# Reordered last-pair tail with a separate bank for the second group's score transposes, and a two-part load of the input gate weights at setup

A Trainium2 kernel in raw Bass, reviewed for correctness before it was run.

## The reference

~~~python
import numpy as np
import jax
import jax.numpy as jnp
def _softmax(x, axis=-1):
    return jax.nn.softmax(x, axis=axis)
def _gelu(x):
    return jax.nn.gelu(x, approximate=True)
def _silu(x):
    return jax.nn.silu(x)
def _sigmoid(x):
    return jax.nn.sigmoid(x)
def _layernorm(x, axis=-1, eps=1e-5):
    m = jnp.mean(x, axis=axis, keepdims=True)
    v = jnp.var(x, axis=axis, keepdims=True)
    return (x - m) / jnp.sqrt(v + eps)
def _scatter_add(tgt, idx, src, axis=0):
    return tgt.at[idx].add(src)
def _segment_sum(src, seg, n):
    return jax.ops.segment_sum(src, seg, n)
kernel_name = 'mk_adj_preln_d2_adj_256_b60210'
def setup_inputs(seed: int = 0):
    np.random.seed(seed)
    _w = jnp.asarray
    def _rec_inputs():
        import jax
        import jax.numpy as jnp
        _gk = jax.random.key(seed)
        x = -0.0002928 + 1 * jax.random.normal(jax.random.fold_in(_gk, 1), (128, 128, 256), jnp.float32)
        _a = jax.random.bernoulli(jax.random.fold_in(_gk, 2), 0.125, (128, 128, 128))
        _a = jnp.logical_or(_a, jnp.swapaxes(_a, -1, -2))
        _a = jnp.logical_or(_a, jnp.eye(128, dtype=bool))
        adj = _a.astype(jnp.int32)
        return x, adj
    x, adj = _rec_inputs()
    def _L0_gnn_setup():
        import jax, jax.numpy as jnp
        import numpy as np
        OUT = 256
        NUM_LAYERS = 3
        def _gru_cell(inp, h, w_ih, w_hh, b_ih, b_hh):
            gi = inp @ w_ih.T + b_ih
            gh = h @ w_hh.T + b_hh
            i_r, i_z, i_n = jnp.split(gi, 3, axis=-1)
            h_r, h_z, h_n = jnp.split(gh, 3, axis=-1)
            r = jax.nn.sigmoid(i_r + h_r)
            z = jax.nn.sigmoid(i_z + h_z)
            n = jnp.tanh(i_n + r * h_n)
            return (1.0 - z) * n + z * h
        key = jax.random.key(seed)
        ks = jax.random.split(key, 8)
        B, N, D = (32, 512, 256)
        x = jax.random.normal(ks[0], (B, N, D), dtype=jnp.float32)
        adj = jax.random.randint(ks[1], (B, N, N), 0, 2, dtype=jnp.int32)
        s = 1.0 / np.sqrt(OUT)
        weight = jax.random.uniform(ks[2], (NUM_LAYERS, OUT, OUT), jnp.float32, -s, s)
        w_ih = jax.random.uniform(ks[3], (3 * OUT, OUT), jnp.float32, -s, s)
        w_hh = jax.random.uniform(ks[4], (3 * OUT, OUT), jnp.float32, -s, s)
        b_ih = jax.random.uniform(ks[5], (3 * OUT,), jnp.float32, -s, s)
        b_hh = jax.random.uniform(ks[6], (3 * OUT,), jnp.float32, -s, s)
        return {'x': x, 'adj': adj, 'weight': weight, 'w_ih': w_ih, 'w_hh': w_hh, 'b_ih': b_ih, 'b_hh': b_hh}
    _L0_gnn_all = _L0_gnn_setup()
    _L0_gnn_in = {k: v for k, v in _L0_gnn_all.items() if k in ('weight', 'w_ih', 'w_hh', 'b_ih', 'b_hh', )}
    del _L0_gnn_all
    def _L1_gnn_setup():
        import jax, jax.numpy as jnp
        import numpy as np
        B, N, F_IN, F_OUT = (8, 2048, 256, 256)
        ALPHA = 0.2
        key = jax.random.key(seed)
        k1, k2, k3, k4 = jax.random.split(key, 4)
        h = jax.random.normal(k1, (B, N, F_IN), dtype=jnp.float32)
        adj = jax.random.randint(k2, (B, N, N), 0, 2, dtype=jnp.int32)
        W = jax.random.normal(k3, (F_OUT, F_IN), dtype=jnp.float32) / np.sqrt(F_IN)
        a = jax.random.normal(k4, (1, 2 * F_OUT), dtype=jnp.float32) / np.sqrt(2 * F_OUT)
        return {'h': h, 'adj': adj, 'W': W, 'a': a}
    _L1_gnn_all = _L1_gnn_setup()
    _L1_gnn_in = {k: v for k, v in _L1_gnn_all.items() if k in ('W', 'a', )}
    del _L1_gnn_all
    return {
        "x": x,
        "adj": adj,
        "L0_gnn_weight": _L0_gnn_in["weight"],
        "L0_gnn_w_ih": _L0_gnn_in["w_ih"],
        "L0_gnn_w_hh": _L0_gnn_in["w_hh"],
        "L0_gnn_b_ih": _L0_gnn_in["b_ih"],
        "L0_gnn_b_hh": _L0_gnn_in["b_hh"],
        "L1_gnn_W": _L1_gnn_in["W"],
        "L1_gnn_a": _L1_gnn_in["a"],
    }
def reference(x, adj, L0_gnn_weight, L0_gnn_w_ih, L0_gnn_w_hh, L0_gnn_b_ih, L0_gnn_b_hh, L1_gnn_W, L1_gnn_a):
    import jax
    import jax.numpy as jnp
    def _L0_gnn_ref(x, adj, weight, w_ih, w_hh, b_ih, b_hh):
        import jax, jax.numpy as jnp
        import numpy as np
        OUT = 256
        NUM_LAYERS = 3
        def _gru_cell(inp, h, w_ih, w_hh, b_ih, b_hh):
            gi = inp @ w_ih.T + b_ih
            gh = h @ w_hh.T + b_hh
            i_r, i_z, i_n = jnp.split(gi, 3, axis=-1)
            h_r, h_z, h_n = jnp.split(gh, 3, axis=-1)
            r = jax.nn.sigmoid(i_r + h_r)
            z = jax.nn.sigmoid(i_z + h_z)
            n = jnp.tanh(i_n + r * h_n)
            return (1.0 - z) * n + z * h
        A = (adj != 0).astype(x.dtype)
        h = x
        L = weight.shape[0]
        for i in range(L):
            m = jnp.einsum('bnd,de->bne', h, weight[i])
            aggr = jnp.einsum('bst,bsd->btd', A, m)
            h = _gru_cell(aggr, h, w_ih, w_hh, b_ih, b_hh)
        return h
    def _L1_gnn_ref(h, adj, W, a):
        import jax, jax.numpy as jnp
        import numpy as np
        B, N, F_IN, F_OUT = (8, 2048, 256, 256)
        ALPHA = 0.2
        Wh = jnp.einsum('bnf,of->bno', h, W)
        Fo = Wh.shape[-1]
        a1 = a[0, :Fo]
        a2 = a[0, Fo:]
        s1 = Wh @ a1
        s2 = Wh @ a2
        e = jax.nn.leaky_relu(s1[:, :, None] + s2[:, None, :], negative_slope=ALPHA)
        mask = adj == 0
        e = jnp.where(mask, -jnp.inf, e)
        att = jax.nn.softmax(e, axis=-1)
        att = jnp.where(mask, 0.0, att)
        return jnp.einsum('bij,bjo->bio', att, Wh)
    h = jnp.maximum(_layernorm(x, axis=-1), 0.0)
    x = x + _L0_gnn_ref(h, adj, L0_gnn_weight, L0_gnn_w_ih, L0_gnn_w_hh, L0_gnn_b_ih, L0_gnn_b_hh)
    h = jnp.maximum(_layernorm(x, axis=-1), 0.0)
    x = x + _L1_gnn_ref(h, adj, L1_gnn_W, L1_gnn_a)
    return x
_drawn_inputs = setup_inputs
def setup_inputs(seed=0):
    import zlib
    import numpy as np
    out = dict(_drawn_inputs(seed))
    spreads = {}
    factors = {}
    for name, (base, spread) in spreads.items():
        noise = np.random.default_rng([zlib.crc32(name.encode()), seed]).standard_normal(out[name].shape)
        drawn = base * np.exp(spread * noise) if base else spread * noise
        out[name] = jnp.asarray(drawn.astype(out[name].dtype))
    for name, factor in factors.items():
        out[name] = (out[name] * factor).astype(out[name].dtype)
    return out
~~~

## The kernel before

This version passed the check below.

Parts that the change does not touch are left out, as marked.

~~~python
from contextlib import ExitStack
import concourse.bass as bass
from concourse import mybir
F32 = mybir.dt.float32
F32R = mybir.dt.float32r
F16 = mybir.dt.float16
I32 = mybir.dt.int32
ALU = mybir.AluOpType
ACT = mybir.ActivationFunctionType
AX_X = mybir.AxisListType.X
P = 128
D = 256
KC = D // P
GROUP = 4
T = GROUP * P
LAYERS = 3
GATES = 3 * KC
ALPHA = 0.2
EPS = 1e-5
MASKED = -1e30
HSCALE = 2048.0
PSCALE = 16384.0
STEPS = ("hn0", "r0", "in0", "z0", "hn1", "r1", "in1", "z1")
SIDE = {
# ... lines 25 to 67 left out
    (5, 3): [("residual", 0, 1, 0), ("attend", 1, 1, -1)],
    (5, 4): [("first_transpose", 0, 1, 1), ("update", 1, 2, 0, 0)],
    (5, 5): [("neighbours", 0, 0, 1, 1), ("stats_att", 0, 0)],
    (5, 6): [("apply_gnn", 1, 1)],
    (5, 7): [("split_gnn", 1, 1), ("apply_att", 0, 0)],
}
SETUP_SIDE = {
    9: [("stats_gnn", 0)],
    17: [("stats_gnn", 1), ("apply_gnn", 0), ("split_gnn", 0)],
    21: [("first_transpose", 0, 0)],
    22: [("neighbours", 0, 0)],
    23: [("first_transpose", 0, 1)],
    24: [("neighbours", 0, 1)],
}
HEAD = [("apply_gnn", 1), ("split_gnn", 1)]
LAST_SLOT_SIDE = {
    (5, 0): [("residual", 0, 0, 0), ("update", 0, 2, 1, 0)],
    (5, 1): [("gather", 1, 1, -1), ("attend", 1, 0, -1)],
    (5, 2): [("residual", 0, 1, 0), ("stats_att", 0, 0)],
    (5, 3): [("attend", 1, 1, -1)],
    (5, 4): [("update", 1, 2, 0, 0), ("apply_att", 0, 0)],
    (5, 5): [("split_att", 0, 0), ("dots", 0, 0, 0)],
    (5, 6): [("dots", 0, 1, 0)],
    (5, 7): [("scores", 0, 0)],
}
TAIL = [("update", 1, 2, 1), ("residual", 1, 0), ("softmax", 0), ("residual", 1, 1), ("stats_att", 1),
        ("probs_transpose", 0), ("gather", 0, 0), ("gather", 0, 1), ("apply_att", 1), ("attend", 0, 0),
        ("split_att", 1), ("dots", 1, 0), ("dots", 1, 1), ("scores", 1), ("softmax", 1),
        ("attend", 0, 1), ("probs_transpose", 1), ("gather", 1, 0), ("gather", 1, 1), ("attend", 1, 0),
        ("attend", 1, 1)]
def per_group(p, a):
    return p * 2 + a + 1
def per_chunk(p, a, c):
    return p * 4 + 2 * a + c + 1
def per_graph(p, a, b):
    return p * 8 + 4 * a + b + 1
def per_gate(p, a, layer, c):
    return p * 12 + 4 * layer + 2 * a + c + 1
def per_later_layer(p, a, layer, c):
    return p * 8 + 4 * (layer - 1) + 2 * a + c + 1
def per_load(p):
    return p * 16 + 16
def wait_reached(engine, semaphore, count):
    if not (isinstance(count, int) and count < 1):
        engine.wait_ge(semaphore, count)
def graph_blocks(nc, x, adj, weight, w_ih, w_hh, b_ih, b_hh, att_w, att_a, out):
    graphs = x.shape[0]
    pairs = graphs // (2 * GROUP)
    assert x.shape[1:] == (P, D) and weight.shape[0] == LAYERS and graphs == pairs * 2 * GROUP
    ctx = ExitStack()
    with ctx:
        def sb(name, shape, dtype):
            return ctx.enter_context(nc.sbuf_tensor(name, shape, dtype))
        def sem(name):
            return ctx.enter_context(nc.semaphore(name))
# ... lines 123 to 149 left out
        def bank(name):
            return ctx.enter_context(nc.psum_tensor(name, [P, 512], F32))
        nb_bank, t_bank = bank("nb_bank"), bank("t_bank")
        KINDS = ("gnn", "att")
# ... lines 154 to 162 left out
        LN_STEPS = 10
# ... lines 164 to 172 left out
        def exists(p):
            return not isinstance(p, int) or 0 <= p < pairs
        def load_gnn(sp, p, a):
            index = sp.snap(p * 2 + a)
            wait_reached(sp, relu_gnn_ready, per_group(p - 1, a))
            sp.dma_start(x_in[a][:], dram_group(x_v, index)).then_inc(x_in_loaded[a], 16)
            wait_reached(sp, adj_s_ready, per_group(p - 1, a))
            sp.dma_start(adj_in[a][:], dram_group(adj_v, index)).then_inc(adj_in_loaded[a], 16)
        def statistics(kind, source):
            for b in range(GROUP):
                last = nc.vector.bn_stats(stats[kind][:, b, :], source[:, b, :])
            last.then_inc(stats_ready[kind], 1)
        def stats_gnn(dve, p, a):
# ... lines 186 to 188 left out
            dve.wait_ge(adj_in_loaded[a], per_load(p))
            wait_reached(dve, nb_done, per_gate(p - 1, a, 2, 1))
            nc.vector.tensor_scalar(adj_s[a][:], adj_in[a][:], 0.0, 1.0 / HSCALE, ALU.not_equal,
                                    ALU.mult).then_inc(adj_s_ready, 1)
# ... lines 193 to 204 left out
        def apply_gnn(act, p, a):
            wait_reached(act, first_t_done, per_chunk(p, a, 0) - 1)
            wait_reached(act, first_h_lo_ready, per_group(p, a) - 1)
            act.wait_ge(ln_step["gnn"], per_group(p, a) * LN_STEPS)
            norm("gnn", x_in[a], relu_gnn, relu_gnn_ready)
            wait_reached(act, nb_done, per_gate(p - 1, a, 2, 1))
            act.wait_ge(relu_gnn_ready, per_group(p, a))
            for c in range(KC):
# ... lines 213 to 250 left out
        def first_transpose_pe(pe, p, a, c):
            pe.wait_ge(relu_gnn_ready, per_group(p, a))
            wait_reached(pe, first_ht_lo_ready, per_chunk(p, a, c) - 1)
            wait_reached(pe, x1_ready, per_chunk(p - 1, a, c))
            group_transposes(relu_gnn, lambda s, b: s[:, b, c * P:(c + 1) * P]).then_inc(first_t_done, 1)
        def neighbours_pe(pe, p, a, layer, c):
# ... lines 257 to 269 left out
        def first_transpose_act(act, p, a, c):
            act.wait_ge(first_t_done, per_chunk(p, a, c))
            nc.scalar.activation(ht[a][:, c, :], t_bank[:], ACT.Copy)
            nc.scalar.activation(ht_hi[0][a][:, c, :], t_bank[:], ACT.Copy).then_inc(first_ht_hi_ready, 1)
        def neighbours_act(act, p, a, layer, c):
            act.wait_ge(nb_done, per_gate(p, a, layer, c))
            nc.scalar.activation(nb_hi[a][:, c, :], nb_bank[:], ACT.Copy).then_inc(nb_hi_ready, 1)
        def low_part(lo, whole, hi, ready):
            nc.vector.tensor_tensor(lo, whole, hi.bitcast(F32), ALU.subtract).then_inc(ready, 1)
        def first_transpose_dve(dve, p, a, c):
            dve.wait_ge(first_ht_hi_ready, per_chunk(p, a, c))
            low_part(ht_lo[0][a][:, c, :], t_bank[:], ht_hi[0][a][:, c, :], first_ht_lo_ready)
        def neighbours_dve(dve, p, a, layer, c):
            dve.wait_ge(nb_hi_ready, per_gate(p, a, layer, c))
            low_part(nb_lo[a][:, c, :], nb_bank[:], nb_hi[a][:, c, :], nb_lo_ready)
        with ExitStack() as setup:
            def tmp(name, shape, dtype=F32):
                return setup.enter_context(nc.sbuf_tensor(name, shape, dtype))
            raw_ih = tmp("raw_ih", [P, GATES, D])
            raw_hh = tmp("raw_hh", [P, GATES, D])
            raw_w = tmp("raw_w", [P, LAYERS, KC, D])
            raw_att = tmp("raw_att", [P, KC, D])
            att_col = tmp("att_col", [P, 2, KC])
            ih_hi = tmp("ih_hi", [P, KC, 3 * D], F32R)
            ih_lo = tmp("ih_lo", [P, KC, 3 * D], F32R)
            w_hi = tmp("w_hi", [P, LAYERS, KC, D], F32R)
            w_lo = tmp("w_lo", [P, LAYERS, KC, D], F32R)
            banks = [setup.enter_context(nc.psum_tensor(f"setup_bank{i}", [P, 512], F32)) for i in range(4)]
            LOADS = ("ih", "w", "hh", "att", "col", "bih", "bhh")
            loaded = {what: setup.enter_context(nc.semaphore(f"{what}_loaded")) for what in LOADS}
            ident_ready = setup.enter_context(nc.semaphore("ident_ready"))
            bank_full = setup.enter_context(nc.semaphore("bank_full"))
            hi_ready = setup.enter_context(nc.semaphore("hi_ready"))
            bank_read = setup.enter_context(nc.semaphore("bank_read"))
            bias_step = setup.enter_context(nc.semaphore("bias_step"))
            COLS = (slice(0, 2 * D), slice(2 * D, 3 * D))
            HALF = (slice(0, 3 * P), slice(3 * P, 6 * P))
            fills = [("ih", k, half) for k in range(KC) for half in range(2)]
            fills += [("w", (layer, k), 0) for layer in range(LAYERS) for k in range(KC)]
            transposed = len(fills)
            fills += [("wi", (0, k), part) for k in range(KC) for part in range(2)]
            fills += [("hh", k, part) for k in range(KC) for part in range(2)]
            fills += [("wi", (1, k), part) for k in range(KC) for part in range(2)]
            fills += [("att", k, 0) for k in range(KC)] + [("col", 0, 0)]
            fills += [("wi", (2, k), part) for k in range(KC) for part in range(2)]
            def setup_order(fill, side):
                for n, (what, where, which) in enumerate(fills):
                    fill(n, what, where, which)
                    for stage, *group in SETUP_SIDE.get(n, ()):
                        if stage in side:
                            side[stage](0, *group)
            def split_target(what, where, which):
                if what == "ih":
                    return ih_hi[:, where, HALF[which]], ih_lo[:, where, HALF[which]], 1.0
                if what == "w":
                    layer, e = where
                    return w_hi[:, layer, e, :], w_lo[:, layer, e, :], 1.0
                if what == "hh":
                    return wh_hi[:, where, COLS[which]], wh_lo[:, where, COLS[which]], (0.5 if which else 1.0)
                if what == "att":
                    return wa_hi[:, where, :], wa_lo[:, where, :], 1.0
                if what == "col":
                    return c12[:, 0, :], c12[:, 1, :], 1.0
                layer, k = where
                return wi_hi[:, layer, k, COLS[which]], wi_lo[:, layer, k, COLS[which]], 1.0
            with nc.Block() as block:
                @block.sync
                def _(sp):
                    sp.dma_start(raw_ih[:], w_ih.rearrange("(c p) e -> p c e", p=P)).then_inc(loaded["ih"], 16)
                    sp.dma_start(raw_w[:], weight.rearrange("l (c p) e -> p l c e", p=P)).then_inc(loaded["w"], 16)
                    load_gnn(sp, 0, 0)
                    sp.dma_start(raw_hh[:], w_hh.rearrange("(c p) e -> p c e", p=P)).then_inc(loaded["hh"], 16)
                    load_gnn(sp, 0, 1)
                    sp.dma_start(raw_att[:], att_w.rearrange("(c p) f -> p c f", p=P)).then_inc(loaded["att"], 16)
                    with nc.allow_non_contiguous_dma(reason="small vectors, once"):
                        sp.dma_start(att_col[:], att_a.rearrange("o (w k p) -> p (o w) k", w=2, p=P)).then_inc(loaded["col"], 16)
                        sp.dma_start(bih[:], b_ih.rearrange("(c p) -> p c", p=P)).then_inc(loaded["bih"], 16)
                        sp.dma_start(bhh[:], b_hh.rearrange("(c p) -> p c", p=P)).then_inc(loaded["bhh"], 16)
                @block.gpsimd
                def _(pool):
                    nc.gpsimd.memset(ident[:], 0.0).then_inc(ident_ready, 1)
                    nc.gpsimd.memset(quarter, 0.25)
                    nc.gpsimd.memset(per_d, 1.0 / D)
                    nc.gpsimd.memset(eps, EPS)
                    nc.gpsimd.memset(minus_half, -0.5).then_inc(ident_ready, 1)
                    pool.wait_ge(ident_ready, 2)
                    nc.gpsimd.affine_select(out=ident[:], in_=ident[:], compare_op=ALU.not_equal, fill=1.0, base=0,
                                            pattern=[[-1, P]], channel_multiplier=1).then_inc(ident_ready, 1)
                    setup_order(lambda *fill: None, {
                        "stats_gnn": lambda p, a: norm_factors(pool, "gnn", p, a, relu_gnn_ready)})
                @block.tensor
                def _(pe):
                    def fill(n, what, where, which):
                        bank = banks[n % 4]
                        if what != "wi":
                            pe.wait_ge(loaded[what], 16)
                        if n >= 4:
                            pe.wait_ge(bank_read, n - 3)
                        if what == "ih":
                            for j in range(3):
                                last = nc.tensor.transpose(bank[:, j * P:(j + 1) * P],
                                                           raw_ih[:, 3 * which + j, where * P:(where + 1) * P], ident[:])
                        elif what == "w":
                            layer, e = where
                            for j in range(KC):
                                last = nc.tensor.transpose(bank[:, j * P:(j + 1) * P],
                                                           raw_w[:, layer, j, e * P:(e + 1) * P], ident[:])
                        elif what == "hh":
                            for j in range(4 if which == 0 else 2):
                                last = nc.tensor.transpose(bank[:, j * P:(j + 1) * P],
                                                           raw_hh[:, 4 * which + j, where * P:(where + 1) * P], ident[:])
                        elif what == "att":
                            for j in range(KC):
                                last = nc.tensor.transpose(bank[:, j * P:(j + 1) * P],
                                                           raw_att[:, j, where * P:(where + 1) * P], ident[:])
                        elif what == "col":
                            for i in range(2):
                                for j in range(KC):
# ... lines 388 to 412 left out
                def _(dve):
# ... lines 414 to 425 left out
                    for what in ("bih", "bhh"):
                        dve.wait_ge(loaded[what], 16)
                    nc.vector.tensor_tensor(b_rz[:], bih[:, 0:4], bhh[:, 0:4], ALU.add).then_inc(bias_step, 1)
                    dve.wait_ge(bias_step, 1)
                    nc.vector.tensor_scalar(b_rz[:], b_rz[:], 0.5, None, ALU.mult)
# ... lines 431 to 441 left out
        hn_b = [sb(f"hn_b{c}", [P, T], F32) for c in range(2)]
        tanh_r = [sb(f"tanh_r{c}", [P, T], F32) for c in range(2)]
        tanh_z = [sb(f"tanh_z{c}", [P, T], F32) for c in range(2)]
        n_pre = [sb(f"n_pre{c}", [P, T], F32) for c in range(2)]
        n_out = [sb(f"n_out{c}", [P, T], F32) for c in range(2)]
        diff = [sb(f"diff{c}", [P, T], F32) for c in range(2)]
        score = sb("score", [P, GROUP, P], F32)
        prob = sb("prob", [P, GROUP, P], F32)
        pt_hi = sb("pt_hi", [P, GROUP, P], F16)
        pt_lo = sb("pt_lo", [P, GROUP, P], F16)
        row_max = sb("row_max", [P, GROUP], F32)
        minus_max = sb("minus_max", [P, GROUP], F32)
        row_sum = sb("row_sum", [P, GROUP], F32)
        row_inv = sb("row_inv", [P, GROUP], F32)
        hn_bank, r_bank, in_bank, z_bank = bank("hn_bank"), bank("r_bank"), bank("in_bank"), bank("z_bank")
        w_bank, s_bank = bank("w_bank"), bank("s_bank")
        def after_gates(p):
            return isinstance(p, int) and p == pairs - 1
        def gather_bank(p, half):
            return r_bank if after_gates(p) and half == 1 else s_bank
        def attend_bank(p, half):
            return (z_bank, nb_bank)[half] if after_gates(p) else w_bank
        x_res_loaded = [sem(f"x_res_loaded{a}") for a in range(2)]
        adj_att_loaded = [sem(f"adj_att_loaded{a}") for a in range(2)]
        out_stored = [sem(f"out_stored{a}") for a in range(2)]
        hn_done, r_done, in_done, z_done = sem("hn_done"), sem("r_done"), sem("in_done"), sem("z_done")
        t_done, res_t_done = sem("t_done"), sem("res_t_done")
        gather_done, s2_done, probs_t_done, attend_done = (sem("gather_done"), sem("s2_done"), sem("probs_t_done"),
                                                       sem("attend_done"))
        hn_ready, tanh_r_ready, n_ready, tanh_z_ready = (sem("hn_ready"), sem("tanh_r_ready"), sem("n_ready"),
                                                         sem("tanh_z_ready"))
        ht_hi_ready = sem("ht_hi_ready")
        h_hi_ready = sem("h_hi_ready")
        relu_att_ready = sem("relu_att_ready")
        u_hi_ready, vt_hi_ready, prob_ready, pt_hi_ready = (sem("u_hi_ready"), sem("vt_hi_ready"),
                                                             sem("prob_ready"), sem("pt_hi_ready"))
        rn_ready, n_pre_ready, diff_ready, zdiff_ready, h_ready = (sem("rn_ready"), sem("n_pre_ready"),
                                                                   sem("diff_ready"), sem("zdiff_ready"),
                                                                   sem("h_ready"))
        ht_lo_ready = sem("ht_lo_ready")
        u_lo_ready, vt_lo_ready, pt_lo_ready = sem("u_lo_ready"), sem("vt_lo_ready"), sem("pt_lo_ready")
        dots_ready = sem("dots_ready")
        mask_ready, sum_ready, leaky_ready, masked_ready, max_ready, minus_max_ready = (
# ... lines 485 to 506 left out
        with nc.Block() as block:
            @block.sync
            def _(sp):
                def store(p, a):
                    index = sp.snap(p * 2 + a)
                    sp.wait_ge(out_ready, per_chunk(p, a, 1))
                    sp.dma_start(dram_group(out_v, index), x_res[a][:]).then_inc(out_stored[a], 16)
                def load_att(p, a):
                    index = sp.snap(p * 2 + a)
                    wait_reached(sp, out_stored[a], per_load(p - 1))
                    sp.dma_start(x_res[a][:], dram_group(x_v, index)).then_inc(x_res_loaded[a], 16)
                    wait_reached(sp, mask_ready, per_group(p - 1, a))
                    sp.dma_start(adj_att[a][:], dram_group(adj_v, index)).then_inc(adj_att_loaded[a], 16)
                def pair(p):
                    for a in range(2):
# ... lines 522 to 533 left out
                for a in range(2):
                    sp.wait_ge(out_stored[a], per_load(pairs - 1))
            @block.tensor
            def _(pe):
                def gate(p, a, layer, name, c):
# ... lines 539 to 545 left out
                    if name == "hn":
                        if c == 0 and layer == 0:
                            pe.wait_ge(first_ht_lo_ready, per_chunk(p, a, 1))
                        elif c == 0:
                            pe.wait_ge(ht_lo_ready, per_later_layer(p, a, layer, 1))
                        wait_reached(pe, hn_ready, n - 1)
                        products(hn_bank[:], from_h).then_inc(hn_done, 1)
                    elif name == "r":
                        wait_reached(pe, tanh_r_ready, n - 1)
                        products(r_bank[:], from_h, stop=False)
                        if c == 0:
                            pe.wait_ge(nb_lo_ready, per_gate(p, a, layer, 1))
                        products(r_bank[:], from_nb, start=False).then_inc(r_done, 1)
                    elif name == "in":
# ... lines 560 to 564 left out
                def columns_of(source, b):
                    return source[:, b * P:(b + 1) * P]
                def transpose(p, a, layer, c):
                    pe.wait_ge(h_ready, per_gate(p, a, layer - 1, c))
                    wait_reached(pe, h_lo_ready, per_later_layer(p, a, layer, c) - 1)
                    if layer == 1 and a == 0 and c == 0:
                        pe.wait_ge(first_ht_lo_ready, per_chunk(p, 1, 1))
                    group_transposes(ht[a][:, c, :], columns_of).then_inc(t_done, 1)
                def residual(p, a, c):
                    pe.wait_ge(h_ready, per_gate(p, a, LAYERS - 1, c))
                    wait_reached(pe, x1_ready, per_chunk(p, a, c) - 1)
                    if a == 0 and c == 0:
                        pe.wait_ge(h_lo_ready, per_later_layer(p, 1, 2, 1))
                    if exists(p + 1) and (a, c) != (0, 0):
                        before = (0, 0) if a == 0 else ((0, 1) if c == 0 else (1, 0))
                        pe.wait_ge(first_ht_lo_ready, per_chunk(p + 1, *before))
                    group_transposes(ht[a][:, c, :], columns_of).then_inc(res_t_done, 1)
                def scores(p, a):
                    pe.wait_ge(dots_ready, per_group(p, a))
                    wait_reached(pe, vt_lo_ready, per_chunk(p, a, 0) - 1)
                    for b in range(GROUP):
                        last = nc.tensor.transpose(s_bank[:, b * P:(b + 1) * P],
                                                   s12[a][:, b, 1:2].broadcast_to([P, P]), ident[:])
                    last.then_inc(s2_done, 1)
                def probs_transpose(p, a):
                    pe.wait_ge(prob_ready, per_group(p, a))
                    for b in range(GROUP):
                        last = nc.tensor.transpose(s_bank[:, b * P:(b + 1) * P], prob[:, b, :], ident[:])
                    last.then_inc(probs_t_done, 1)
                def gather(p, a, half):
                    n = per_chunk(p, a, half)
                    pe.wait_ge(u_lo_ready, per_group(p, a))
                    pe.wait_ge(pt_lo_ready, per_group(p, a))
                    if after_gates(p) and half == 1:
                        pe.wait_ge(tanh_r_ready, per_gate(p, 1, LAYERS - 1, 1))
                        if a == 1:
                            pe.wait_ge(vt_lo_ready, n - 2)
                    elif half == 1:
                        pe.wait_ge(vt_lo_ready, n - 1)
                    for k in range(KC):
                        for i in range(2):
                            b = 2 * half + i
                            target = gather_bank(p, half)[:, (2 * k + i) * P:(2 * k + i + 1) * P]
                            cols = slice(k * P, (k + 1) * P)
                            last = products(target, [(u_hi[a][:, b, cols], u_lo[a][:, b, cols],
                                                      pt_hi[:, b, :], pt_lo[:, b, :])])
                    last.then_inc(gather_done, 1)
                def attend(p, a, half):
                    n = per_chunk(p, a, half)
                    pe.wait_ge(vt_lo_ready, n)
                    if after_gates(p) and a == 0:
                        pe.wait_ge(tanh_z_ready, per_gate(p, 1, LAYERS - 1, 1))
                        pe.wait_ge(nb_lo_ready, per_gate(p, 1, LAYERS - 1, 1))
                    else:
                        wait_reached(pe, out_ready, n - 2 if after_gates(p) else n - 1)
                    for i in range(2):
                        nodes = slice((2 * half + i) * P, (2 * half + i + 1) * P)
# ... lines 622 to 629 left out
            def _(act):
                def gate(p, a, layer, name, c):
                    n = per_gate(p, a, layer, c)
                    if name == "hn":
                        act.wait_ge(hn_done, n)
                        wait_reached(act, rn_ready, n - 2)
                        nc.scalar.activation(hn_b[c][:], hn_bank[:], ACT.Identity,
                                             bias=b_hn[:, c:c + 1]).then_inc(hn_ready, 1)
                    elif name == "r":
                        act.wait_ge(r_done, n)
# ... lines 640 to 642 left out
                    elif name == "z":
                        act.wait_ge(n_pre_ready, n)
                        wait_reached(act, h_ready, n - 2)
                        nc.scalar.activation(n_out[c][:], n_pre[c][:], ACT.Tanh,
                                             bias=bih[:, 4 + c:5 + c]).then_inc(n_ready, 1)
                        act.wait_ge(z_done, n)
                        wait_reached(act, zdiff_ready, n - 2)
                        nc.scalar.activation(tanh_z[c][:], z_bank[:], ACT.Tanh, bias=b_rz[:, 2 + c:3 + c],
                                             scale=0.5).then_inc(tanh_z_ready, 1)
                def split_state(p, a, layer, c):
                    act.wait_ge(h_ready, per_gate(p, a, layer - 1, c))
                    nc.scalar.activation(ht_hi[layer % 2][a][:, c, :], ht[a][:, c, :],
                                         ACT.Copy).then_inc(ht_hi_ready, 1)
                def apply_att(p, a):
                    wait_reached(act, u_lo_ready, per_group(p, a) - 1)
                    wait_reached(act, dots_ready, per_group(p, a) - 1)
                    act.wait_ge(ln_step["att"], per_group(p, a) * LN_STEPS)
                    norm("att", x_res[a], relu_att, relu_att_ready)
                def split_att(p, a):
                    wait_reached(act, gather_done, per_chunk(p, 0, 0) - 1)
                    act.wait_ge(relu_att_ready, per_group(p, a))
                    nc.scalar.activation(u_hi[a][:], relu_att[:], ACT.Copy, scale=HSCALE).then_inc(u_hi_ready, 1)
                def transpose(p, a, layer, c):
                    act.wait_ge(t_done, per_later_layer(p, a, layer, c))
                    nc.scalar.activation(h_hi[a][:, c].rearrange("p b t -> p (b t)"), t_bank[:], ACT.Copy,
                                         scale=HSCALE).then_inc(h_hi_ready, 1)
                def softmax(p, a):
                    act.wait_ge(minus_max_ready, per_group(p, a))
                    wait_reached(act, probs_t_done, per_group(p, a) - 1)
# ... lines 672 to 674 left out
                    last.then_inc(prob_ready, 1)
                def probs_transpose(p, a):
                    act.wait_ge(probs_t_done, per_group(p, a))
                    wait_reached(act, gather_done, per_chunk(p, a, 0) - 1)
                    nc.scalar.activation(pt_hi[:].rearrange("p b t -> p (b t)"), s_bank[:], ACT.Copy,
                                         scale=PSCALE).then_inc(pt_hi_ready, 1)
                def gather(p, a, half):
                    act.wait_ge(gather_done, per_chunk(p, a, half))
                    wait_reached(act, attend_done, per_chunk(p, a, 0) - 1)
                    nc.scalar.activation(vt_hi[:, :, 2 * P * half:2 * P * (half + 1)],
                                         gather_bank(p, half)[:].rearrange("p (k t) -> p k t", k=KC), ACT.Copy,
# ... lines 686 to 693 left out
            def _(dve):
                def gate(p, a, layer, name, c):
                    n = per_gate(p, a, layer, c)
                    if name == "r":
                        dve.wait_ge(hn_ready, n)
                        dve.wait_ge(tanh_r_ready, n)
                        wait_reached(dve, n_ready, n - 2)
                        nc.vector.scalar_tensor_tensor(n_pre[c][:], tanh_r[c][:], 1.0, hn_b[c][:], ALU.add,
                                                       ALU.mult).then_inc(rn_ready, 1)
                    elif name == "in":
                        dve.wait_ge(rn_ready, n)
                        dve.wait_ge(in_done, n)
                        nc.vector.tensor_tensor(n_pre[c][:], n_pre[c][:], in_bank[:], ALU.add).then_inc(n_pre_ready, 1)
                def update(p, a, layer, c):
                    n = per_gate(p, a, layer, c)
                    dve.wait_ge(n_ready, n)
# ... lines 710 to 718 left out
                def split_state(p, a, layer, c):
                    q = layer % 2
                    dve.wait_ge(ht_hi_ready, per_later_layer(p, a, layer, c))
                    low_part(ht_lo[q][a][:, c, :], ht[a][:, c, :], ht_hi[q][a][:, c, :], ht_lo_ready)
                def stats_att(p, a):
                    dve.wait_ge(x1_ready, per_chunk(p, a, 1))
                    wait_reached(dve, ln_step["att"], (per_group(p, a) - 1) * LN_STEPS)
                    statistics("att", x_res[a])
                def transpose(p, a, layer, c):
                    dve.wait_ge(h_hi_ready, per_later_layer(p, a, layer, c))
                    nc.vector.scalar_tensor_tensor(h_lo[a][:, c].rearrange("p b t -> p (b t)"), t_bank[:], HSCALE,
                                                   h_hi[a][:, c].rearrange("p b t -> p (b t)"), ALU.mult,
                                                   ALU.subtract).then_inc(h_lo_ready, 1)
                def residual(p, a, c):
                    dve.wait_ge(x_res_loaded[a], per_load(p))
                    dve.wait_ge(res_t_done, per_chunk(p, a, c))
                    part = x_res[a][:, :, c * P:(c + 1) * P]
                    nc.vector.tensor_tensor(part, part, t_bank[:].rearrange("p (b t) -> p b t", b=GROUP),
                                            ALU.add).then_inc(x1_ready, 1)
                def split_att(p, a):
                    dve.wait_ge(u_hi_ready, per_group(p, a))
                    wait_reached(dve, gather_done, per_chunk(p, 0, 0) - 1)
                    nc.vector.scalar_tensor_tensor(u_lo[a][:], relu_att[:], HSCALE, u_hi[a][:], ALU.mult,
                                                   ALU.subtract).then_inc(u_lo_ready, 1)
                def dots(p, a, half):
                    for b in (2 * half, 2 * half + 1):
                        for i in range(2):
                            last = nc.vector.tensor_tensor_reduce(dot_terms[:, b, i, :], relu_att[:, b, :],
                                                                  c12[:, i, :], 1.0, 0.0, ALU.mult, ALU.add,
                                                                  s12[a][:, b, i:i + 1])
                    if half == 1:
                        last.then_inc(dots_ready, 1)
                def scores(p, a):
                    n = per_group(p, a)
                    dve.wait_ge(adj_att_loaded[a], per_load(p))
                    wait_reached(dve, probs_t_done, n - 1)
                    nc.vector.tensor_scalar(prob[:], adj_att[a][:], 0.0, MASKED, ALU.is_equal,
                                            ALU.mult).then_inc(mask_ready, 1)
                    dve.wait_ge(s2_done, n)
                    wait_reached(dve, prob_ready, n - 1)
                    nc.vector.tensor_tensor(score[:], s_bank[:].rearrange("p (b t) -> p b t", b=GROUP),
                                            s12[a][:, :, 0:1].broadcast_to([P, GROUP, P]),
                                            ALU.add).then_inc(sum_ready, 1)
                    dve.wait_ge(sum_ready, n)
                    nc.vector.scalar_tensor_tensor(score[:], score[:], ALPHA, score[:], ALU.mult,
                                                   ALU.max).then_inc(leaky_ready, 1)
                    dve.wait_ge(leaky_ready, n)
                    dve.wait_ge(mask_ready, n)
                    nc.vector.tensor_tensor(score[:], score[:], prob[:], ALU.add).then_inc(masked_ready, 1)
                    dve.wait_ge(masked_ready, n)
                    nc.vector.tensor_reduce(row_max[:], score[:], AX_X, ALU.max).then_inc(max_ready, 1)
                    dve.wait_ge(max_ready, n)
                    nc.vector.tensor_scalar(minus_max[:], row_max[:], -1.0, None, ALU.mult).then_inc(minus_max_ready, 1)
                def probs_transpose(p, a):
                    n = per_group(p, a)
                    dve.wait_ge(prob_ready, n)
                    nc.vector.reciprocal(row_inv[:], row_sum[:]).then_inc(inv_ready, 1)
                    dve.wait_ge(inv_ready, n)
                    nc.vector.scalar_tensor_tensor(row_scale[a][:], row_max[:], 0.5 * MASKED, row_inv[:], ALU.is_gt,
                                                   ALU.mult).then_inc(row_scale_ready, 1)
                    dve.wait_ge(pt_hi_ready, n)
                    nc.vector.scalar_tensor_tensor(pt_lo[:].rearrange("p b t -> p (b t)"), s_bank[:], PSCALE,
                                                   pt_hi[:].rearrange("p b t -> p (b t)"), ALU.mult,
                                                   ALU.subtract).then_inc(pt_lo_ready, 1)
                def gather(p, a, half):
                    dve.wait_ge(vt_hi_ready, per_chunk(p, a, half))
                    part = slice(2 * P * half, 2 * P * (half + 1))
                    nc.vector.scalar_tensor_tensor(vt_lo[:, :, part],
                                                   gather_bank(p, half)[:].rearrange("p (k t) -> p k t", k=KC),
                                                   1.0 / (HSCALE * PSCALE), vt_hi[:, :, part].bitcast(F32),
                                                   ALU.mult, ALU.subtract).then_inc(vt_lo_ready, 1)
                def attend(p, a, half):
                    dve.wait_ge(attend_done, per_chunk(p, a, half))
                    dve.wait_ge(row_scale_ready, per_group(p, a))
                    for i in range(2):
# ... lines 794 to 811 left out
_INS = ["x", "adj", "L0_gnn_weight", "L0_gnn_w_ih", "L0_gnn_w_hh", "L0_gnn_b_ih", "L0_gnn_b_hh", "L1_gnn_W",
        "L1_gnn_a"]
def kernel(**inputs):
# ... lines 815 to 820 left out
    for name in _INS:
        a = _np.ascontiguousarray(inputs[name])
        arrays[f"in_{name}_dram"] = a
        args.append(nc.dram_tensor(f"in_{name}_dram", a.shape, _mybir.dt.from_np(a.dtype), kind="ExternalInput").ap())
    out = nc.dram_tensor("out_dram", inputs["x"].shape, _mybir.dt.float32, kind="ExternalOutput").ap()
# ... lines 826 to 829 left out
~~~

## The change

The change shortens the two ends of the kernel. At setup, `w_ih` arrives in two DMAs, so the transposes of its first three row blocks start before the rest has landed. At the end, the last pair's attention work is reordered so that group 1's normalisation, split, dots and scores overlap group 0's softmax and gather. Group 1's score transposes use the now idle `hn_bank`, so they need not wait for `s_bank`.

~~~diff
--- before.py
+++ after.py
@@ -87,15 +87,14 @@
     (5, 3): [("attend", 1, 1, -1)],
     (5, 4): [("update", 1, 2, 0, 0), ("apply_att", 0, 0)],
     (5, 5): [("split_att", 0, 0), ("dots", 0, 0, 0)],
     (5, 6): [("dots", 0, 1, 0)],
-    (5, 7): [("scores", 0, 0)],
 }
-TAIL = [("update", 1, 2, 1), ("residual", 1, 0), ("softmax", 0), ("residual", 1, 1), ("stats_att", 1),
-        ("probs_transpose", 0), ("gather", 0, 0), ("gather", 0, 1), ("apply_att", 1), ("attend", 0, 0),
-        ("split_att", 1), ("dots", 1, 0), ("dots", 1, 1), ("scores", 1), ("softmax", 1),
-        ("attend", 0, 1), ("probs_transpose", 1), ("gather", 1, 0), ("gather", 1, 1), ("attend", 1, 0),
-        ("attend", 1, 1)]
+TAIL = [("update", 1, 2, 1), ("residual", 1, 0), ("residual", 1, 1), ("stats_att", 1), ("scores", 0),
+        ("apply_att", 1), ("split_att", 1), ("softmax", 0), ("dots", 1, 0), ("dots", 1, 1),
+        ("probs_transpose", 0), ("scores", 1), ("gather", 0, 0), ("gather", 0, 1), ("softmax", 1),
+        ("attend", 0, 0), ("attend", 0, 1), ("probs_transpose", 1), ("gather", 1, 0), ("gather", 1, 1),
+        ("attend", 1, 0), ("attend", 1, 1)]
 def per_group(p, a):
     return p * 2 + a + 1
 def per_chunk(p, a, c):
     return p * 4 + 2 * a + c + 1
@@ -294,18 +293,18 @@
             ih_lo = tmp("ih_lo", [P, KC, 3 * D], F32R)
             w_hi = tmp("w_hi", [P, LAYERS, KC, D], F32R)
             w_lo = tmp("w_lo", [P, LAYERS, KC, D], F32R)
             banks = [setup.enter_context(nc.psum_tensor(f"setup_bank{i}", [P, 512], F32)) for i in range(4)]
-            LOADS = ("ih", "w", "hh", "att", "col", "bih", "bhh")
+            LOADS = ("ih", "ih_tail", "w", "hh", "att", "col", "bih", "bhh")
             loaded = {what: setup.enter_context(nc.semaphore(f"{what}_loaded")) for what in LOADS}
             ident_ready = setup.enter_context(nc.semaphore("ident_ready"))
             bank_full = setup.enter_context(nc.semaphore("bank_full"))
             hi_ready = setup.enter_context(nc.semaphore("hi_ready"))
             bank_read = setup.enter_context(nc.semaphore("bank_read"))
             bias_step = setup.enter_context(nc.semaphore("bias_step"))
             COLS = (slice(0, 2 * D), slice(2 * D, 3 * D))
             HALF = (slice(0, 3 * P), slice(3 * P, 6 * P))
-            fills = [("ih", k, half) for k in range(KC) for half in range(2)]
+            fills = [("ih", k, half) for half in range(2) for k in range(KC)]
             fills += [("w", (layer, k), 0) for layer in range(LAYERS) for k in range(KC)]
             transposed = len(fills)
             fills += [("wi", (0, k), part) for k in range(KC) for part in range(2)]
             fills += [("hh", k, part) for k in range(KC) for part in range(2)]
@@ -334,9 +333,12 @@
                 return wi_hi[:, layer, k, COLS[which]], wi_lo[:, layer, k, COLS[which]], 1.0
             with nc.Block() as block:
                 @block.sync
                 def _(sp):
-                    sp.dma_start(raw_ih[:], w_ih.rearrange("(c p) e -> p c e", p=P)).then_inc(loaded["ih"], 16)
+                    ih_v = w_ih.rearrange("(c p) e -> p c e", p=P)
+                    for half in range(2):
+                        sp.dma_start(raw_ih[:, 3 * half:3 * half + 3], ih_v[:, 3 * half:3 * half + 3]).then_inc(
+                            loaded["ih_tail" if half else "ih"], 16)
                     sp.dma_start(raw_w[:], weight.rearrange("l (c p) e -> p l c e", p=P)).then_inc(loaded["w"], 16)
                     load_gnn(sp, 0, 0)
                     sp.dma_start(raw_hh[:], w_hh.rearrange("(c p) e -> p c e", p=P)).then_inc(loaded["hh"], 16)
                     load_gnn(sp, 0, 1)
@@ -361,9 +363,9 @@
                 def _(pe):
                     def fill(n, what, where, which):
                         bank = banks[n % 4]
                         if what != "wi":
-                            pe.wait_ge(loaded[what], 16)
+                            pe.wait_ge(loaded["ih_tail" if what == "ih" and which else what], 16)
                         if n >= 4:
                             pe.wait_ge(bank_read, n - 3)
                         if what == "ih":
                             for j in range(3):
@@ -456,8 +458,10 @@
         hn_bank, r_bank, in_bank, z_bank = bank("hn_bank"), bank("r_bank"), bank("in_bank"), bank("z_bank")
         w_bank, s_bank = bank("w_bank"), bank("s_bank")
         def after_gates(p):
             return isinstance(p, int) and p == pairs - 1
+        def scores_bank(p, a):
+            return hn_bank if after_gates(p) and a == 1 else s_bank
         def gather_bank(p, half):
             return r_bank if after_gates(p) and half == 1 else s_bank
         def attend_bank(p, half):
             return (z_bank, nb_bank)[half] if after_gates(p) else w_bank
@@ -580,11 +584,14 @@
                         pe.wait_ge(first_ht_lo_ready, per_chunk(p + 1, *before))
                     group_transposes(ht[a][:, c, :], columns_of).then_inc(res_t_done, 1)
                 def scores(p, a):
                     pe.wait_ge(dots_ready, per_group(p, a))
-                    wait_reached(pe, vt_lo_ready, per_chunk(p, a, 0) - 1)
+                    if after_gates(p) and a == 1:
+                        pe.wait_ge(hn_ready, per_gate(p, 1, LAYERS - 1, 1))
+                    else:
+                        wait_reached(pe, vt_lo_ready, per_chunk(p, a, 0) - 1)
                     for b in range(GROUP):
-                        last = nc.tensor.transpose(s_bank[:, b * P:(b + 1) * P],
+                        last = nc.tensor.transpose(scores_bank(p, a)[:, b * P:(b + 1) * P],
                                                    s12[a][:, b, 1:2].broadcast_to([P, P]), ident[:])
                     last.then_inc(s2_done, 1)
                 def probs_transpose(p, a):
                     pe.wait_ge(prob_ready, per_group(p, a))
@@ -755,9 +762,9 @@
                     nc.vector.tensor_scalar(prob[:], adj_att[a][:], 0.0, MASKED, ALU.is_equal,
                                             ALU.mult).then_inc(mask_ready, 1)
                     dve.wait_ge(s2_done, n)
                     wait_reached(dve, prob_ready, n - 1)
-                    nc.vector.tensor_tensor(score[:], s_bank[:].rearrange("p (b t) -> p b t", b=GROUP),
+                    nc.vector.tensor_tensor(score[:], scores_bank(p, a)[:].rearrange("p (b t) -> p b t", b=GROUP),
                                             s12[a][:, :, 0:1].broadcast_to([P, GROUP, P]),
                                             ALU.add).then_inc(sum_ready, 1)
                     dve.wait_ge(sum_ready, n)
                     nc.vector.scalar_tensor_tensor(score[:], score[:], ALPHA, score[:], ALU.mult,
~~~

## The check

The check is the build for the chip, then a run in the instruction-level simulator with its race detector on. The run must end, and the outputs must be finite and agree with the reference within bounds. The ways it can end:

A. it passes
B. a data race: two accesses to the same memory (SBUF, PSUM or DRAM) that nothing orders, a PSUM bank conflict among them
C. a semaphore race: a wait that different increments can meet, or an increment or clear that is not ordered with a wait and can change what the wait sees
D. deadlock or hang: instructions wait on each other for ever, whether the build finds the cycle, the simulator stops, or the run times out
E. NaN or inf turns up in an output or on the way
F. wrong values: finite, but they differ from the reference by more than the check allows
G. a read of memory that was never written or still holds another tile's data, or an access out of bounds
H. the build refuses the kernel: no space, an operand or instruction that the hardware rules do not allow, or a check of the builder such as low-precision accumulation
I. the chip stops the program with an error

## The review, before the run

The tail is traced with `p = pairs - 1 = 15`, on the reading that every engine walks the one `TAIL` list.

**`s_bank`.** This is the first risk, because PE `scores(1)` no longer waits on `vt_lo_ready`.
- That wait used to protect group 0's gather result from `probs_transpose(1)`, which itself waits only on `prob_ready`.
- PE now runs `attend(0,0)` and `attend(0,1)` before `probs_transpose(1)`, and both begin with `pe.wait_ge(vt_lo_ready, n)`. The DVE and ACT reads of `s_bank` are therefore complete.
- Earlier uses are also ordered. `probs_transpose(0)` follows `prob_ready`, which follows the DVE score read. `gather(0,0)` waits on `pt_lo_ready`.

**`hn_bank`.**
- Its last gate reader is ACT, which increments `hn_ready`. `per_gate(15, 1, 2, 1)` is 192, exactly the last gate's count.
- DVE reads the score transposes after `s2_done`. PE and DVE both choose the bank through `scores_bank(p, a)`. Nothing uses the bank afterwards.

**`prob`, `score`, `minus_max`.** DVE `scores(1)` waits on `probs_t_done` at n-1 before writing the mask. It waits on `prob_ready` at n-1 before overwriting `score` and, later, `minus_max`. ACT `softmax(1)` waits on `minus_max_ready`, which covers DVE's mask read.

**`row_max`, `row_sum`.** DVE runs `probs_transpose(0)` before `scores(1)`. With DVE's own waits in `scores(1)` on `sum_ready`, `leaky_ready` and `masked_ready`, its reciprocal and `row_scale` reads therefore precede the new `row_max`. They also precede `minus_max_ready(1)`, which gates ACT's new `row_sum`.

**`relu_att`, `u_hi`, `u_lo`, `s12`.**
- `apply_att(1)` waits for group 0's `u_lo_ready` and `dots_ready`, both produced in slot 5.
- `split_att(1)` now comes before gather 0, but writes only index 1 of the split buffers. It waits for the previous pair's gathers.
- `dots(1)` follows DVE's `u_hi_ready` wait and, besides `dot_terms`, writes only `s12[1]`.

**`pt_*`, `vt_*`, output banks.** `pt_hi` waits for `gather_done` of (0,1). `vt_hi` for group 1 waits for `attend_done` of (0,1). `gather(1,1)` waits on `vt_lo_ready` at n-2 for `r_bank`. The `z_bank` and `nb_bank` waits on `out_ready` at n-2 still name the same group's half.

**Deadlock.** Every wait points to an earlier item or to a producer within the same item:
- scores 0 → softmax 0 → probs_transpose 0 → scores 1
- dots 1 → scores 1 → softmax 1 → probs_transpose 1

Counts such as `dots_ready`, `s2_done` and `prob_ready` still rise in group order, because group 0 precedes group 1 in dots, scores and softmax alike.

**Setup.**
- The first DMA fills blocks 0–2 and the second fills blocks 3–5. The fill reads `3 * which + j` and waits on `ih_tail` exactly when `which` is 1.
- Each load semaphore receives one increment of 16.
- The fill reorder swaps only n=1 and n=2. `split_target` uses the tuple, and `transposed` stays 10. `SETUP_SIDE` starts at 9, so it is unaffected.
- The two destination slices are disjoint and their last dimension is contiguous.

**Space and numerics.** There is no new PSUM bank and one more setup semaphore. The arithmetic is unchanged.

**Least trusted place.** The dispatcher that consults `LAST_SLOT_SIDE` is not shown, and key `(5, 7)` has been deleted.
- If the table replaces `SIDE` for that slot with `.get(..., ())`, as `SETUP_SIDE` is read, the step is simply empty.
- If it is merged over `SIDE`, the old `(5, 7)` entry returns. `apply_att(15, 0)` would then run twice, rewriting `relu_att` beside `dots` and adding an extra `relu_att_ready`. That would be a race.
- Direct indexing would fail the build. Replacement looks likelier, since the old table covered the whole slot.

Chances: A 84%, B 7%, C 1%, D 3%, E 0.5%, F 2%, G 0.5%, H 1.5%, I 0.5%.

Forecast: A

## The result

The version passed the check.

## An earlier try

An earlier version of this change deadlocked:

~~~text
DeadlockException: Deadlock detected!
simulate(): machine quiescent with 13 timeline(s) still parked — deadlock:
  core 0 I-3141: parked on DeviceAcquire { device: Engine { engine: PE, component: WAIT_STAGE }, role: OTHER, parts: DeviceParts { mask: 65535, mode: 0 } }
  core 0 I-3141: parked on SemWait { wait: SyncWait { sync_type: semaphore, id: 167, ant_name: Some("vt_lo_ready"), wait_mode: sem_ge_imm, wait_value: Some(62), wait_reg: None }, receive_overhead_ns: 29 }
  core 0 I-3142: parked on DeviceAcquire { device: Engine { engine: PE, component: WAIT_STAGE }, role: OTHER, parts: DeviceParts { mask: 65535, mode: 0 } }
  core 0 I-3143: parked on DeviceAcquire { device: Engine { engine: PE, component: WAIT_STAGE }, role: OTHER, parts: DeviceParts { mask: 65535, mode: 0 } }
  core 0 I-3144: parked on DeviceAcquire { device: Engine { engine: PE, component: WAIT_STAGE }, role: OTHER, parts: DeviceParts { mask: 65535, mode: 0 } }
  core 0 I-3146: parked on DeviceAcquire { device: Engine { engine: PE, component: WAIT_STAGE }, role: OTHER, parts: DeviceParts { mask: 65535, mode: 0 } }
[cut]
~~~

From that version to this one:

~~~diff
--- before.py
+++ after.py
@@ -453,18 +453,20 @@
         pt_lo = sb("pt_lo", [P, GROUP, P], F16)
         row_max = sb("row_max", [P, GROUP], F32)
         minus_max = sb("minus_max", [P, GROUP], F32)
         row_sum = sb("row_sum", [P, GROUP], F32)
         row_inv = sb("row_inv", [P, GROUP], F32)
         hn_bank, r_bank, in_bank, z_bank = bank("hn_bank"), bank("r_bank"), bank("in_bank"), bank("z_bank")
         w_bank, s_bank = bank("w_bank"), bank("s_bank")
         def after_gates(p):
             return isinstance(p, int) and p == pairs - 1
+        def scores_bank(p, a):
+            return hn_bank if after_gates(p) and a == 1 else s_bank
         def gather_bank(p, half):
             return r_bank if after_gates(p) and half == 1 else s_bank
         def attend_bank(p, half):
             return (z_bank, nb_bank)[half] if after_gates(p) else w_bank
         x_res_loaded = [sem(f"x_res_loaded{a}") for a in range(2)]
         adj_att_loaded = [sem(f"adj_att_loaded{a}") for a in range(2)]
         out_stored = [sem(f"out_stored{a}") for a in range(2)]
         hn_done, r_done, in_done, z_done = sem("hn_done"), sem("r_done"), sem("in_done"), sem("z_done")
         t_done, res_t_done = sem("t_done"), sem("res_t_done")
@@ -577,21 +579,24 @@
                     wait_reached(pe, x1_ready, per_chunk(p, a, c) - 1)
                     if a == 0 and c == 0:
                         pe.wait_ge(h_lo_ready, per_later_layer(p, 1, 2, 1))
                     if exists(p + 1) and (a, c) != (0, 0):
                         before = (0, 0) if a == 0 else ((0, 1) if c == 0 else (1, 0))
                         pe.wait_ge(first_ht_lo_ready, per_chunk(p + 1, *before))
                     group_transposes(ht[a][:, c, :], columns_of).then_inc(res_t_done, 1)
                 def scores(p, a):
                     pe.wait_ge(dots_ready, per_group(p, a))
-                    wait_reached(pe, vt_lo_ready, per_chunk(p, a, 0) - 1)
+                    if after_gates(p) and a == 1:
+                        pe.wait_ge(hn_ready, per_gate(p, 1, LAYERS - 1, 1))
+                    else:
+                        wait_reached(pe, vt_lo_ready, per_chunk(p, a, 0) - 1)
                     for b in range(GROUP):
-                        last = nc.tensor.transpose(s_bank[:, b * P:(b + 1) * P],
+                        last = nc.tensor.transpose(scores_bank(p, a)[:, b * P:(b + 1) * P],
                                                    s12[a][:, b, 1:2].broadcast_to([P, P]), ident[:])
                     last.then_inc(s2_done, 1)
                 def probs_transpose(p, a):
                     pe.wait_ge(prob_ready, per_group(p, a))
                     for b in range(GROUP):
                         last = nc.tensor.transpose(s_bank[:, b * P:(b + 1) * P], prob[:, b, :], ident[:])
                     last.then_inc(probs_t_done, 1)
                 def gather(p, a, half):
                     n = per_chunk(p, a, half)
@@ -752,19 +757,19 @@
                         last.then_inc(dots_ready, 1)
                 def scores(p, a):
                     n = per_group(p, a)
                     dve.wait_ge(adj_att_loaded[a], per_load(p))
                     wait_reached(dve, probs_t_done, n - 1)
                     nc.vector.tensor_scalar(prob[:], adj_att[a][:], 0.0, MASKED, ALU.is_equal,
                                             ALU.mult).then_inc(mask_ready, 1)
                     dve.wait_ge(s2_done, n)
                     wait_reached(dve, prob_ready, n - 1)
-                    nc.vector.tensor_tensor(score[:], s_bank[:].rearrange("p (b t) -> p b t", b=GROUP),
+                    nc.vector.tensor_tensor(score[:], scores_bank(p, a)[:].rearrange("p (b t) -> p b t", b=GROUP),
                                             s12[a][:, :, 0:1].broadcast_to([P, GROUP, P]),
                                             ALU.add).then_inc(sum_ready, 1)
                     dve.wait_ge(sum_ready, n)
                     nc.vector.scalar_tensor_tensor(score[:], score[:], ALPHA, score[:], ALU.mult,
                                                    ALU.max).then_inc(leaky_ready, 1)
                     dve.wait_ge(leaky_ready, n)
                     dve.wait_ge(mask_ready, n)
                     nc.vector.tensor_tensor(score[:], score[:], prob[:], ALU.add).then_inc(masked_ready, 1)
                     dve.wait_ge(masked_ready, n)
~~~

## Which parts matter

Each of these was run through the same check:

- the change without its part at lines 307 to 338 (from `fills = [("ih", k, half) for k in range(KC) for half in range(2)]`) of the kernel before: deadlocked ("DeadlockException: Deadlock detected! / simulate(): machine quiescent with 58 timeline(s) still parked — deadlock: /   core 0 I-121: parked on DeviceAcquire { device: Engine { engine: PE, component: WAIT_STAGE }, role: OTHER, parts: DeviceParts { mask: 65535, mode: 0 } }")
- the change without its part at lines 365 to 365 (from `pe.wait_ge(loaded[what], 16)`) of the kernel before: failed with a data race ("RaceCondition: Single-core race (core 0) / READ(raw_ih) without proper synchronization with prior op WRITE(raw_ih) that updates ih_tail_loaded to 16, but this READ only waited on ih_tail_loaded >= 0. The prior op is SDMA packets on HWDGE queue of SP (qSPDynamicHW) engines 0,1,2,3,4,5,6,7,8,9,10,11,12,13,14,15 (#1 on engine 0). / Prior Instruction I-53 :  SP DMACopy out=[dt.float32@raw_ih_set+768:[[1536, 128], [256, 3], [1, 256]]] in=[dt.float32@in_L0_gnn_w_ih_dram_set+98304:[[256, 128], [32768, 3], [1, 256]]] queue=qSPDynamicHW mode=Copy oob_is_err=True ")
- the change without its part at lines 584 to 759 (from `wait_reached(pe, vt_lo_ready, per_chunk(p, a, 0) - 1)`) of the kernel before: deadlocked ("DeadlockException: Deadlock detected! / simulate(): machine quiescent with 13 timeline(s) still parked — deadlock: /   core 0 I-3141: parked on DeviceAcquire { device: Engine { engine: PE, component: WAIT_STAGE }, role: OTHER, parts: DeviceParts { mask: 65535, mode: 0 } }")

## Why

**Score transposes of group 1.** The shape gives 128 graphs, so `pairs` is 16 and the last pair is 15. On PE, the new `TAIL` places `("scores", 1)` before `("gather", 0, 0)` and `("gather", 0, 1)`.

The old guard `wait_reached(pe, vt_lo_ready, per_chunk(p, a, 0) - 1)` asks for 60 + 2 + 0 + 1 - 1 = 62 here. The increment to 62 belongs to chunk (15, 0, 1). It needs `gather_done` from PE's own later `gather(15, 0, 1)`, then the copy on ACT and the subtraction on DVE.

- The waiter, `scores(15, 1)`, comes first in PE's code.
- The holder, `gather(15, 0, 1)`, comes later in the same in-order stream, so it can never issue.

The earlier try parked a PE instruction on `vt_lo_ready` with value 62. The run without the lines 584 to 759 part also deadlocked, with 13 timelines parked and the same first parked line.

**Why the wait could go.** It protected `s_bank`, and in the last pair group 1's scores no longer write there: PE and DVE both use `scores_bank(p, a)`, which gives `hn_bank`.
- Dropping the wait but keeping `s_bank` would let PE overwrite the transposed probabilities of group 0 before ACT and DVE had read them, because `dots_ready` orders neither read (not run).
- Changing the bank on only one of the two engines would make DVE read the wrong bank (not run).

**Taking over `hn_bank`.** `pe.wait_ge(hn_ready, per_gate(p, 1, LAYERS - 1, 1))` asks for 180 + 8 + 2 + 1 + 1 = 192. That is the last gate's ACT read of the bank. The data chain behind `dots_ready` for group 1 appears to imply this already: final state, residual, normalisation, then dots, with DVE's `dve.wait_ge(hn_ready, n)` inside it. No run left the wait out alone, so whether it is needed is not settled.

**`s_bank` in the later steps.** `probs_transpose(1)` waits on PE only for `prob_ready`. It stands after `attend(0, 0)`, whose `pe.wait_ge(vt_lo_ready, n)` asks for 61. DVE's read of group 0's first gather half is then complete, and it follows ACT's read through `vt_hi_ready`. Moving `probs_transpose(1)` ahead of that `attend` would remove this order (not run).

**Single buffers shared by both groups.** DVE `scores(15, 1)` waits for `probs_t_done` at 31 before it writes the mask into `prob`, and for `prob_ready` at 31 before it writes `score`. DVE runs `probs_transpose(0)` first, so `row_sum` and `row_max` of group 0 are read before `minus_max_ready` reaches 32 and lets ACT start `softmax(1)`.

**Split load.** Each half of `raw_ih` has its own semaphore with one increment of 16, and PE picks it with `loaded["ih_tail" if what == "ih" and which else what]`.
- With the old wait kept, the run failed with a race. The write at `raw_ih_set+768` (3 × 256) is the second half, and the read had `only waited on ih_tail_loaded >= 0`.
- Without the lines 307 to 338 part, the single DMA raises only `ih`, while PE still waits for `ih_tail`. That run deadlocked with 58 timelines. The printed text names no semaphore, but the code leaves `ih_tail` without any increment.

**Not settled.** The code that reads `LAST_SLOT_SIDE` is left out. The pass shows that deleting key `(5, 7)` did no harm in this check, but not by what mechanism. No run shown tried an order of `TAIL` besides the old and the new one.

## On a chip

No chip run is shown, so the time gained and the result there are both open. The Trainium skill's page "PSUM — Partial Sum Buffer" says that the chip does not arbitrate when two engines meet in one bank and quadrant: it raises an error and data may be wrong. On a chip the reuse of `hn_bank` and `s_bank` therefore rests on the waits in the code and on the order of instructions within each engine.

## The review in hindsight

The review forecast a pass and was right. The deciding step was on `s_bank`: it asked what the removed `vt_lo_ready` wait used to protect, and found the replacement order in `attend(0,0)` and `attend(0,1)` ahead of `probs_transpose(1)`. Its count of 192 for `hn_ready` and its matching of `3 * which + j` to `ih_tail` were also correct. The left-out runs confirm that the load wait matters.

One slip of wording changes nothing: for group 1, `n - 2` in `attend` names group 0's chunk of the same half, not "the same group's half". One gap is small but real. The review describes the old wait only as protection that was lost. It does not work out that the wait's value, 62, comes from a gather that now stands later on PE, so that keeping it would deadlock. The old line and the new `TAIL` show this without a run. Its deadlock paragraph covers the waits and chains of the new order, not the cycle that the old wait would have made.

The doubt about key `(5, 7)` was fair, since the dispatcher is not printed.

## What to carry to other kernels

When steps of a static schedule are reordered, evaluate each wait with real numbers and find the step that supplies that count. If that step, or one it depends on, comes later on the waiting in-order engine, the wait deadlocks, as the earlier try did. Before removing such a wait, name the buffer it protected and check which other wait now orders each remaining user of it. If the new user moves to another buffer, change producer and consumer alike and check what orders it after that buffer's last use. When a load is split in two, give each part its own semaphore and change loader and reader together: the runs with one side left out ended in a race and in a deadlock.
